# Full-height operands for the expert-bias matmul of the last phase, and the final gamma multiply shared between two engines

A Trainium2 kernel in raw Bass, reviewed for correctness before it was run.

## The reference

~~~python
import numpy as np
import jax
import jax.numpy as jnp
def _softmax(x, axis=-1):
    return jax.nn.softmax(x, axis=axis)
def _gelu(x):
    return jax.nn.gelu(x, approximate=True)
def _silu(x):
    return jax.nn.silu(x)
def _sigmoid(x):
    return jax.nn.sigmoid(x)
def _layernorm(x, axis=-1, eps=1e-05):
    m = jnp.mean(x, axis=axis, keepdims=True)
    v = jnp.var(x, axis=axis, keepdims=True)
    return (x - m) / jnp.sqrt(v + eps)
def _scatter_add(tgt, idx, src, axis=0):
    return tgt.at[idx].add(src)
def _segment_sum(src, seg, n):
    return jax.ops.segment_sum(src, seg, n)
kernel_name = 'mk_xattn_ffn_d1_seqx_r8_ffca9c'
def setup_inputs(seed: int=0):
    np.random.seed(seed)
    _w = jnp.asarray
    def _rec_inputs():
        import jax
        import jax.numpy as jnp
        _rk = jax.random.key(seed)
        x = -0.0002928 + 1 * jax.random.normal(jax.random.fold_in(_rk, 1), (128, 64, 128), jnp.float32)
        _lenS = 64 - jax.random.randint(jax.random.fold_in(_rk, 7), (128,), 0, max(1, 64 // 4) + 1, jnp.int32)
        _lenS2 = 64 - jax.random.randint(jax.random.fold_in(_rk, 8), (128,), 0, max(1, 64 // 4) + 1, jnp.int32)
        _ctx_1024P = jax.random.normal(jax.random.fold_in(_rk, 11), (128, 16, 128), jnp.float32)
        _ctx_1024c = jax.random.dirichlet(jax.random.fold_in(_rk, 511), 0.3 * jnp.ones((16,), jnp.float32), (128, 64))
        _ctx_1024t = jnp.einsum('bsk,bkd->bsd', _ctx_1024c, _ctx_1024P)
        _ctx_1024t = _ctx_1024t * jax.lax.rsqrt(jnp.mean(jnp.square(_ctx_1024t)) + 1e-12) * 0.953939
        ctx_1024 = -1.39393e-06 + 0.999914 * (_ctx_1024t + 0.3 * jax.random.normal(jax.random.fold_in(_rk, 611), (128, 64, 128), jnp.float32))
        return (x, ctx_1024)
    x, ctx_1024 = _rec_inputs()
    def _L0_xattn_setup():
        import jax, jax.numpy as jnp
        import numpy as np
        B, S, D, H = (2, 256, 128, 16)
        HD = D // H
        SCALE = HD ** (-0.5)
        NEG = -1000000000.0
        key = jax.random.key(seed)
        ks = jax.random.split(key, 7)
        w_std = 1.0 / np.sqrt(D)
        return {'query': jax.random.normal(ks[0], (B, S, D), dtype=jnp.float32), 'key': jax.random.normal(ks[1], (B, S, D), dtype=jnp.float32), 'value': jax.random.normal(ks[2], (B, S, D), dtype=jnp.float32), 'Wq': jax.random.normal(ks[3], (D, D), dtype=jnp.float32) * w_std, 'Wk': jax.random.normal(ks[4], (D, D), dtype=jnp.float32) * w_std, 'Wv': jax.random.normal(ks[5], (D, D), dtype=jnp.float32) * w_std, 'Wo': jax.random.normal(ks[6], (D, D), dtype=jnp.float32) * w_std}
    _L0_xattn_all = _L0_xattn_setup()
    _L0_xattn_in = {k: v for k, v in _L0_xattn_all.items() if k in ('Wq', 'Wk', 'Wv', 'Wo')}
    del _L0_xattn_all
    def _L0_ffn_setup():
        import jax, jax.numpy as jnp
        import numpy as np
        B, S, D, F, E, TOP_K = (4, 256, 128, 512, 8, 2)
        LN_EPS = 1e-05
        key = jax.random.key(seed)
        ks = jax.random.split(key, 4)
        sc = lambda fan_in: 1.0 / np.sqrt(fan_in)
        return {'x': jax.random.normal(ks[0], (B, S, D), jnp.float32), 'W1': jax.random.normal(ks[1], (E, D, F), jnp.float32) * sc(D), 'b1': jnp.zeros((E, F), jnp.float32), 'W2': jax.random.normal(ks[2], (E, F, D), jnp.float32) * sc(F), 'b2': jnp.zeros((E, D), jnp.float32), 'Wr': jax.random.normal(ks[3], (D, E), jnp.float32) * sc(D), 'br': jnp.zeros((E,), jnp.float32), 'gamma': jnp.ones((D,), jnp.float32), 'beta': jnp.zeros((D,), jnp.float32)}
    _L0_ffn_all = _L0_ffn_setup()
    _L0_ffn_in = {k: v for k, v in _L0_ffn_all.items() if k in ('W1', 'b1', 'W2', 'b2', 'Wr', 'br', 'gamma', 'beta')}
    del _L0_ffn_all
    return {'x': x, 'ctx_1024': ctx_1024, 'L0_xattn_Wq': _L0_xattn_in['Wq'], 'L0_xattn_Wk': _L0_xattn_in['Wk'], 'L0_xattn_Wv': _L0_xattn_in['Wv'], 'L0_xattn_Wo': _L0_xattn_in['Wo'], 'L0_ffn_W1': _L0_ffn_in['W1'], 'L0_ffn_b1': _L0_ffn_in['b1'], 'L0_ffn_W2': _L0_ffn_in['W2'], 'L0_ffn_b2': _L0_ffn_in['b2'], 'L0_ffn_Wr': _L0_ffn_in['Wr'], 'L0_ffn_br': _L0_ffn_in['br'], 'L0_ffn_gamma': _L0_ffn_in['gamma'], 'L0_ffn_beta': _L0_ffn_in['beta']}
def reference(x, ctx_1024, L0_xattn_Wq, L0_xattn_Wk, L0_xattn_Wv, L0_xattn_Wo, L0_ffn_W1, L0_ffn_b1, L0_ffn_W2, L0_ffn_b2, L0_ffn_Wr, L0_ffn_br, L0_ffn_gamma, L0_ffn_beta):
    import jax
    import jax.numpy as jnp
    def _L0_xattn_ref(query, key, value, Wq, Wk, Wv, Wo):
        import jax, jax.numpy as jnp
        import numpy as np
        B, S, D, H = (2, 256, 128, 16)
        HD = D // H
        SCALE = HD ** (-0.5)
        NEG = -1000000000.0
        b, sq, d = query.shape
        sk = key.shape[1]
        q = (query @ Wq.T).reshape(b, sq, H, HD).transpose(0, 2, 1, 3)
        k = (key @ Wk.T).reshape(b, sk, H, HD).transpose(0, 2, 1, 3)
        v = (value @ Wv.T).reshape(b, sk, H, HD).transpose(0, 2, 1, 3)
        scores = jnp.einsum('bhqd,bhkd->bhqk', q, k) * SCALE
        causal = jnp.arange(sq)[:, None] >= jnp.arange(sk)[None, :]
        scores = jnp.where(causal[None, None], scores, NEG)
        attn = jax.nn.softmax(scores, axis=-1)
        out = jnp.einsum('bhqk,bhkd->bhqd', attn, v)
        out = out.transpose(0, 2, 1, 3).reshape(b, sq, d)
        return out @ Wo.T
    def _L0_ffn_ref(x, W1, b1, W2, b2, Wr, br, gamma, beta):
        import jax, jax.numpy as jnp
        import numpy as np
        B, S, D, F, E, TOP_K = (4, 256, 128, 512, 8, 2)
        LN_EPS = 1e-05
        b, s, d = x.shape
        e = Wr.shape[1]
        rw = jax.nn.softmax(x.mean(axis=1) @ Wr + br, axis=-1)
        x_flat = x.reshape(-1, d)
        rw_tok = jnp.repeat(rw, s, axis=0)
        tk_w, tk_i = jax.lax.top_k(rw_tok, TOP_K)
        tk_w = jax.nn.softmax(tk_w, axis=-1)
        h = jax.nn.gelu(jnp.einsum('nd,edf->enf', x_flat, W1) + b1[:, None, :], approximate=False)
        expert_out = jnp.einsum('enf,efd->end', h, W2) + b2[:, None, :]
        onehot = jax.nn.one_hot(tk_i, e, dtype=x.dtype)
        cw = jnp.einsum('nk,nke->ne', tk_w, onehot)
        out = jnp.einsum('ne,end->nd', cw, expert_out).reshape(b, s, d)
        y = out + x
        mu = y.mean(axis=-1, keepdims=True)
        var = y.var(axis=-1, keepdims=True)
        return (y - mu) / jnp.sqrt(var + LN_EPS) * gamma + beta
    x = x + _L0_xattn_ref(_layernorm(x, axis=-1), ctx_1024, ctx_1024, L0_xattn_Wq, L0_xattn_Wk, L0_xattn_Wv, L0_xattn_Wo)
    x = x + _L0_ffn_ref(_layernorm(x, axis=-1), L0_ffn_W1, L0_ffn_b1, L0_ffn_W2, L0_ffn_b2, L0_ffn_Wr, L0_ffn_br, L0_ffn_gamma, L0_ffn_beta)
    return x
_drawn_inputs = setup_inputs
def setup_inputs(seed=0):
    import zlib
    import numpy as np
    out = dict(_drawn_inputs(seed))
    spreads = {'L0_ffn_b1': (0.0, 0.372),
     'L0_ffn_b2': (0.0, 0.273),
     'L0_ffn_br': (0.0, 0.1),
     'L0_ffn_gamma': (1.0, 0.2),
     'L0_ffn_beta': (0.0, 0.1)}
    factors = {}
    for name, (base, spread) in spreads.items():
        noise = np.random.default_rng([zlib.crc32(name.encode()), seed]).standard_normal(out[name].shape)
        drawn = base * np.exp(spread * noise) if base else spread * noise
        out[name] = jnp.asarray(drawn.astype(out[name].dtype))
    for name, factor in factors.items():
        out[name] = (out[name] * factor).astype(out[name].dtype)
    return out
~~~

## The kernel before

This version passed the check below.

Parts that the change does not touch are left out, as marked.

~~~python
from contextlib import ExitStack
import numpy as np
import concourse.bass as bass
from concourse import mybir
F32 = mybir.dt.float32
F32R = mybir.dt.float32r
BF16 = mybir.dt.bfloat16
I32 = mybir.dt.int32
ALU = mybir.AluOpType
ACT = mybir.ActivationFunctionType
AX = mybir.AxisListType
NB, S, D = 128, 64, 128
H, HD = 16, 8
E, F = 8, 512
FC = F // 128
SCALE = HD ** -0.5
EPS = 1e-5
MASKED = -1e30
NT = NB // 2
NP = NT // 2
GB = 8
HALF = GB // 2 * S
MAXBLK = (2 * NB + (GB - 1) * E) // GB
SLOTS = (MAXBLK + 1) * GB
NOBATCH = NB
# ... lines 26 to 32 left out
def build(nc, x, ctxT, wq, wk, wv, wo, w1, b1, w2, b2, wr, br, gamma, beta, out):
    es = ExitStack()
    with es:
        def sb(name, shape, dt=F32):
            return es.enter_context(nc.sbuf_tensor(name, shape, dt))
        def sem(name):
            return es.enter_context(nc.semaphore(name))
        X = sb("x_res", [128, NT, D])
        ZT = sb("zT", [128, (NB + GB) * S])
        YT = sb("yT", [128, (NB + GB) * S])
        W1R = sb("w1_raw", [128, 2, F])
        W2R = sb("w2_raw", [128, 2, F])
        B1A = sb("b1_all", [128, E + 1, FC])
        B2A = sb("b2_all", [E, D])
        WR = sb("wr", [128, E])
        BR = sb("br", [128, E])
        GAM = sb("gamma_bc", [128, D])
        BET = sb("beta_bc", [128, D])
        WQ = sb("wq", [128, D])
        WK = sb("wk", [128, D])
        WV = sb("wv", [128, 2, D // 2])
        WO = sb("wo", [128, D])
        WOZ = sb("wo_half", [128, 2, D])
        ident = sb("ident", [128, 128])
        identb = sb("ident_bf", [128, 128], BF16)
        cmask = sb("causal_mask", [128, 8, S], BF16)
# ... lines 59 to 69 left out
        IOT = sb("iota_int", [128, SLOTS], I32)
        bcol = sb("batch_minus_filler", [128, 2])
        CT = sb("ctxT_pair", [128, 2, 256])
        XN = sb("xn", [128, 2, D])
        XK = sb("xnT_and_kT", [128, 512])
        QR = sb("q_by_row_group", [128, 2, 4, 4, S])
        KM = sb("k_by_head", [128, 2, 4, 4, S])
        VM = sb("v_blocks", [128, 2, 4, 8, 2, HD])
        SS = sb("scores_shifted", [128, 2, 512])
        PP = sb("probs", [128, 4, 512])
        PT = sb("probsT", [128, 2, 512])
        AT = sb("attnT", [128, 2, 2, 128])
        MX = sb("row_max", [128, 2, 8])
        SM = sb("row_sum", [128, 2, 8])
        RC = sb("row_sum_recip", [128, 2, 8])
# ... lines 85 to 92 left out
        ZZ = sb("z_pair", [128, 2, D])
        ZS = sb("z_sums", [128, NB])
        RL = sb("router", [128, 12, E])
        RV = sb("router_cols", [128, 16])
        CWT = sb("combine_T", [E, 128 + 24])
        NE1 = sb("expert_counts", [E, 4])
        NEI = sb("expert_counts_int", [E, 2], I32)
        NEB = sb("expert_blocks_bc", [E, 128])
        STI = sb("block_starts_int", [128, E + 1], I32)
        IDX = sb("slot_batch_int", [1, SLOTS], I32)
        OH = PP[:, 2:4, 0:SLOTS]
        OHF = PP[:, 1, 0:SLOTS]
        CW = sb("slot_weight", [128, SLOTS])
        XR = PP[:, 0:1, :].rearrange("p a (h t) -> p (a h) t", h=2)
        XGH = sb("gather_hi", [128, 2, HALF], F32R)
        XGL = sb("gather_lo", [128, 2, HALF], F32R)
        W1H = sb("w1_hi", [128, 2, F], F32R)
        W1L = sb("w1_lo", [128, 2, F], F32R)
        W2H = sb("w2_hi", [128, 2, F], F32R)
        W2L = sb("w2_lo", [128, 2, F], F32R)
        B1E = sb("b1_expert", [128, 2, FC])
        G = QR[:, :, :, :, :].rearrange("p a b c d -> p (a b c d)").rearrange("p (h c t) -> p h c t", h=2, c=FC)
        GH = sb("gelu_hi", [128, 2, FC, HALF], F32R)
        GL = sb("gelu_lo", [128, 2, FC, HALF], F32R)
        ST3 = sb("ln3_stats", [128, 4, 4, 6])
        MV3 = sb("ln3_mv", [128, 4, 4, 2])
        RS3 = sb("ln3_rstd", [128, 4, 4])
        NB3 = sb("ln3_shift", [128, 4, 4])
        CWX = ZT[0:E, 0:2048].rearrange("p (k t) -> p k t", k=4)
        YN = KM[:, :, :, :, :].rearrange("p a b c d -> p (a b c d)").rearrange("p (k m d) -> p k m d", k=4, m=4)
        bank = [es.enter_context(nc.psum_tensor(f"bank{n}", [128, 512], F32)) for n in range(8)]
        S_ps, T_ps, A_ps, J0, J1 = bank[0:2], bank[2:4], bank[4:6], bank[6], bank[7]
        d_w, d_x, d_late = sem("d_weights"), sem("d_x"), sem("d_late")
        d_out = [sem(f"d_out{k}") for k in range(4)]
        d_ex = [sem("d_experts_even"), sem("d_experts_odd")]
        d_ct = [sem("d_ctx_even"), sem("d_ctx_odd")]
        g_const, g_chain, v_setup, v_chain = sem("g_const"), sem("g_chain"), sem("v_setup"), sem("v_chain")
        p_s, v_max, v_sub, a_exp = sem("p_scores"), sem("v_max"), sem("v_shifted"), sem("a_exp")
        v_sum, v_rcp, g_norm = sem("v_sum"), sem("v_rcp"), sem("g_norm")
        p_t, a_pt, p_pv = sem("p_probsT"), sem("a_probsT"), sem("p_pv")
        a_at, p_w, v_x2, v_bn1, v_mv1, v_bn2, v_mv2 = (sem("a_attnT"), sem("p_wo"), sem("v_x2"), sem("v_bn1"),
                                                       sem("v_mv1"), sem("v_bn2"), sem("v_mv2"))
# ... lines 135 to 145 left out
        g_xr = sem("g_gather_last")
        a_hi, g_lo = sem("a_gather_hi"), sem("g_gather_lo")
        a_whi, g_w0, v_w, v_b1 = (sem("a_weights_hi"), sem("g_weights_0_split"), sem("v_weights_split"),
                                  sem("v_b1_expert"))
        v_wl = sem("v_weights_lo_part")
        p_begun = sem("p_expert_begun")
        p_h, a_g, a_gh, v_gh, v_gl, g_gl, p_o, v_c = (sem("p_hidden"), sem("a_gelu"), sem("a_gelu_hi"),
                                                      sem("v_gelu_hi"), sem("v_gelu_lo"), sem("g_gelu_lo"),
                                                      sem("p_ffn_out"), sem("v_combined"))
        p_y, v_bn3, v_mv3, g_eps3, g_rs3, v_nb3 = (sem("p_y"), sem("v_bn3"), sem("v_mv3"), sem("g_eps3"),
                                                   sem("g_rstd3"), sem("v_shift3"))
        v_bn3p, v_mv3p, a_ynp = sem("v_bn3_part"), sem("v_mv3_part"), sem("a_y_normed_part")
        a_cw = sem("a_token_weights")
        a_yn, g_gam, v_out = sem("a_y_normed"), sem("g_gamma"), sem("v_out")
        block = es.enter_context(nc.Block())
        def load_values(engine, cells, least, most, unchecked=None):
            return nc.values_load_multi_w_load_instructions(cells, engines=(engine,), min_val=least, max_val=most,
                                                            skip_runtime_bounds_check_because=unchecked)[1]
        def expert_bounds(engine, e2):
            return load_values(engine, STI[0:1, bass.ds(2 * e2, 3)], 0, MAXBLK)
        def half_batches(engine, g, half):
            return load_values(engine, IDX[0:1, bass.ds(8 * g + 4 * half, 4)], 0, NB + GB - 1,
                               "a batch or filler by the one-hots")
        def hidden_bank(half, c):
            return bank[c if half == 0 else (4, 5, 0, 1)[c]]
        @block.sync
        def _(sp):
# ... lines 173 to 176 left out
            def gather(g):
                for half in range(2):
                    b = half_batches(mybir.EngineType.SP, g, half)
                    sp.wait_ge(g_lo, 2 * g + (half + 1))
                    for k in range(3):
                        sp.dma_start(XR[:, half, S * k:S * k + S],
                                     ZT[:, bass.ds(b[k] * S, S)]).then_inc(d_xr[half], 16)
            def gather_experts(e2, more):
                bounds = expert_bounds(mybir.EngineType.SP, e2)
                for par in range(2):
# ... lines 187 to 191 left out
                    elif more:
                        settle(sp, v_setup)
                        sp.wait_ge(v_w, 2 * e2 + (par + 1))
                        load_expert(w1[bass.ds(2 * e2 + (par + 2), 1)].rearrange("o p f -> (o p) f"),
                                    w2[bass.ds(2 * e2 + (par + 2), 1)].rearrange("o f d -> (o f) d"), par)
                return bounds[2]
            xv = x.rearrange("(t p) d -> p t d", p=128)
            sp.dma_start(X[:, 0:4, :], xv[:, 0:4, :]).then_inc(d_x, 16)
            for w_sb, w_dram in ((WQ[:, :], wq), (WK[:, :], wk), (WV[:, :, :], wv), (WO[:, :], wo)):
                sp.dma_start(w_sb, w_dram).then_inc(d_w, 16)
            for p in range(2):
                sp.dma_start(CT[:, p, :], ctxT[:, 256 * p:256 * p + 256]).then_inc(d_ct[p], 16)
            for w_sb, w_dram in ((B1A[:, 0:E, :], b1), (B2A[:, :], b2), (WR[:, :], wr),
                                 (BR[:, :], br.partition_broadcast(128)),
                                 (GAM[:, :], gamma.partition_broadcast(128)),
                                 (BET[:, :], beta.partition_broadcast(128))):
                sp.dma_start(w_sb, w_dram).then_inc(d_late, 16)
            sp.wait_ge(d_x, 16)
            sp.dma_start(X[:, 4:8, :], xv[:, 4:8, :]).then_inc(d_x, 16)
            with sp.Fori(1, NP // 2 - 1) as i:
                sp.wait_ge(d_x, 16 * i + 16)
                sp.dma_start(X[:, bass.ds(i * 4 + 4, 4), :], xv[:, bass.ds(i * 4 + 4, 4), :]).then_inc(d_x, 16)
                for par in range(2):
                    sp.wait_ge(p_v, 2 * i + (par - 1))
                    sp.dma_start(CT[:, par, :], ctxT[:, bass.ds(i * 512 + par * 256, 256)]).then_inc(d_ct[par], 16)
            for par in range(2):
                sp.wait_ge(p_v, NP - 3 + par)
                sp.dma_start(CT[:, par, :], ctxT[:, 256 * (NP - 2 + par):256 * (NP - 1 + par)]).then_inc(d_ct[par], 16)
            for e in range(2):
                load_expert(w1[e], w2[e], e)
            sp.wait_ge(v_r, 6)
            sp.wait_ge(g_w0, 2)
            sp.wait_ge(a_zt, NP)
            with sp.Fori(0, E // 2 - 1) as e2:
                gather_experts(e2, True)
            gather(gather_experts(E // 2 - 1, False))
            for k in range(4):
                sp.nop().then_inc(d_out[k], 16)
            ov = out.rearrange("(t p) d -> p t d", p=128)
            with sp.Fori(0, 4) as o:
                for k in range(4):
                    sp.wait_ge(v_out, o * 4 + (k + 1))
                    sp.dma_start(ov[:, bass.ds(o * 16 + 4 * k, 4), :], YN[:, k, :, :]).then_inc(d_out[k], 16)
            for k in range(4):
                sp.wait_ge(d_out[k], 80)
        @block.tensor
        def _(pe):
            def prep_xk(P, par):
                ge(pe, a_xn, P + 1)
                ge(pe, a_q, P)
                for k in range(2):
                    nc.tensor.transpose(J0[:, 128 * k:128 * k + 128], XN[:, k, :], ident[:, :])
                nc.tensor.matmul(J0[:, 256:512], WK[:, :], CT[:, par, :], start=True, stop=True).then_inc(p_xk, 1)
            def prep_q(P):
                ge(pe, a_xk, P + 1)
                nc.tensor.matmul(J0[:, 0:256], WQ[:, :], XK[:, 0:256], start=True, stop=True).then_inc(p_q, 1)
            def prep_v(P, par, x2_before):
                ge(pe, v_x2, x2_before)
# ... lines 250 to 269 left out
            def turn(i, k):
                U = 8 * i + k
# ... lines 272 to 277 left out
            def attend(i, k):
# ... lines 279 to 284 left out
                for b in range(4):
                    mm = nc.tensor.matmul(A_ps[k // 2 % 2][32 * b:32 * b + 32, 128 * (k % 2):128 * (k % 2) + 128],
                                          VM[:, par, s, 2 * b:2 * b + 2, :, :].rearrange("p a b c -> p (a b c)"),
                                          PT[:, k % 2, 128 * b:128 * b + 128], start=True, stop=True)
                mm.then_inc(p_pv, 1)
            def project(T, t, z_before, v_before):
                ge(pe, a_at, T + 1)
# ... lines 292 to 307 left out
            def steps(i):
                static = isinstance(i, int)
                for u in range(8):
# ... lines 311 to 329 left out
                    if s == 3 and more:
                        prep_v(P + 1, (h + 1) % 2, 4 * i + 2 * h - 1)
            pe.wait_ge(g_const, 1)
            pe.wait_ge(v_setup, 1)
            pe.wait_ge(d_w, 64)
# ... lines 335 to 344 left out
            turn_z(NP - 1, NT)
            pe.wait_ge(d_late, 96)
            pe.wait_ge(v_zs, NP)
            pe.wait_ge(a_q, NP)
            nc.tensor.matmul(J0[:, 0:E], ZS[:, :], WR[:, :], start=True, stop=True).then_inc(p_r, 1)
            pe.wait_ge(v_r, 2)
            pe.wait_ge(a_zt, NP)
            nc.tensor.transpose(J1[0:E, 0:128], RL[:, CWR, :], ident[:, :])
            nc.tensor.matmul(A_ps[0][:, 0:E], before[:, :], RL[:, SEL, :], start=True, stop=True)
            nc.tensor.matmul(A_ps[1][0:E, 0:1], RL[:, SEL, :], ones[:, 0:1], start=True, stop=True).then_inc(p_r, 1)
            pe.wait_ge(v_r, 3)
            nc.tensor.matmul(J0[:, 0:E + 1], NEB[:, :], before[0:E, 0:E + 1], start=True, stop=True).then_inc(p_r, 1)
            pe.wait_ge(v_r, 4)
            nc.tensor.matmul(J0[0:1, 0:SLOTS], bcol[:, 0:1], OH[:, 0, :], start=True, stop=False)
            nc.tensor.matmul(J0[0:1, 0:SLOTS], bcol[:, 1:2], OHF, start=False, stop=True).then_inc(p_r, 1)
            pe.wait_ge(v_r, 5)
            nc.tensor.matmul(J1[:, 0:SLOTS], ones[:, :], OH[:, 1, :], start=True, stop=True).then_inc(p_r, 1)
            pe.nop().then_inc(p_h, 8)
            pe.nop().then_inc(p_o, 2)
            pe.wait_ge(v_r, 7)
            pe.wait_ge(g_w0, 2)
            with pe.Fori(0, E // 2) as e2:
                bounds = expert_bounds(mybir.EngineType.PE, e2)
                for par in range(2):
                    pe.wait_ge(v_w, 2 * e2 + (par + 1))
                    pe.nop().then_inc(p_begun, 1)
                    with pe.Fori(bounds[par], bounds[par + 1]) as g:
                        for half in range(2):
                            pe.wait_ge(g_lo, 2 * g + (half + 3))
                            for c in range(FC):
# ... lines 375 to 379 left out
                                nc.tensor.matmul(ps, W1L[:, par, cols], XGH[:, half, :],
                                                 start=False, stop=True).then_inc(p_h, 1)
                        for half in range(2):
                            pe.wait_ge(v_c, 8 * g + (4 * half + 4))
                            ps = bank[6 + half][:, 0:HALF]
                            for c in range(FC):
                                pe.wait_ge(g_gl if c < 2 else v_gl, 4 * g + (2 * half + c % 2 + 5))
                                cols = slice(128 * c, 128 * c + 128)
                                nc.tensor.matmul(ps, W2H[:, par, cols], GH[:, half, c, :], start=(c == 0), stop=False)
                                nc.tensor.matmul(ps, W2H[:, par, cols], GL[:, half, c, :], start=False, stop=False)
                                mm = nc.tensor.matmul(ps, W2L[:, par, cols], GH[:, half, c, :],
                                                      start=False, stop=(c == FC - 1))
                            mm.then_inc(p_o, 1)
            blocks = pe.value_load(STI[0:1, E:E + 1], min_val=1, max_val=MAXBLK)
            pe.wait_ge(v_c, 8 * blocks + 8)
            for n in range(NT // 4):
                k = n % 4
                ge(pe, a_yn, n - 3)
                ge(pe, a_cw, n + 1)
                for m in range(4):
                    t, ps = 4 * n + m, bank[k][:, 128 * m:128 * m + 128]
                    nc.tensor.matmul(ps, CWX[:, k, 128 * m:128 * m + 128], B2A[:, :], start=True, stop=False)
                    mm = nc.tensor.matmul(ps, YT[:, 128 * t:128 * t + 128], ident[:, :], start=False, stop=True)
                mm.then_inc(p_y, 1)
        @block.scalar
        def _(act):
            def prep_v(P, par):
                act.wait_ge(p_v, P + 1)
                ge(act, p_pv, 4 * P - 4)
                for j2 in range(2):
                    rows = slice(64 * j2, 64 * j2 + 64)
                    ins = nc.scalar.activation(VM[rows, par, :, :, j2, :].rearrange("p b g d -> p (b g) d"),
                                               J1[rows, 0:256].rearrange("p (n d) -> p n d", d=HD), ACT.Copy)
                    ins.then_inc(a_vh if j2 == 0 else a_v, 1)
# ... lines 414 to 439 left out
            def keep_z(P):
                act.wait_ge(p_zt, P + 1)
                nc.scalar.activation(ZT[:, bass.ds(P * 256, 256)], J1[:, 0:256], ACT.Copy).then_inc(a_zt, 1)
            def steps(i):
                static = isinstance(i, int)
                for u in range(8):
# ... lines 446 to 458 left out
                    if not static or 0 <= U - 3 < NB:
                        act.wait_ge(p_t, U - 2)
                        ge(act, p_pv, U - 4)
                        nc.scalar.activation(PT[:, (u - 3) % 2, :], T_ps[(u - 3) % 2][:, :],
                                             ACT.Copy).then_inc(a_pt, 1)
                    if s == 3 and (not static or P + 2 < NP):
                        norm1(P + 2)
                    if s == 0 and (not static or 0 <= P - 3 < NP):
                        norm2(P - 3)
                    if u % 2 == 1 and (not static or 0 <= U - 5 < NB):
                        t = (u - 5) // 2 % 2
                        act.wait_ge(p_pv, U - 3)
                        ge(act, p_w, 4 * i + (u // 2 - 3))
                        nc.scalar.activation(AT[:, t, :, :].rearrange("p b q -> p (b q)"),
# ... lines 473 to 497 left out
            split_hi(1, 0)
            act.wait_ge(g_const, 3)
            act.wait_ge(a_zt, NP)
            nc.scalar.activation(YT[:, :], ZT[:, :], ACT.Copy).then_inc(a_yt, 1)
            nc.scalar.activation(RV[:, 15:16], RV[:, 8:9], ACT.Gelu)
            act.nop().then_inc(a_g, 8)
# ... lines 504 to 511 left out
            with act.Fori(0, E // 2) as e2:
                bounds = expert_bounds(mybir.EngineType.Activation, e2)
                for par in range(2):
# ... lines 515 to 518 left out
                    with act.Fori(bounds[par], bounds[par + 1]) as g:
                        for half in range(2):
                            for c in range(FC):
                                ps, b1e = hidden_bank(half, c)[:, 0:HALF], B1E[:, par, c:c + 1]
                                act.wait_ge(p_h, 8 * g + (4 * half + c + 9))
                                if c == 0:
                                    act.wait_ge(p_o, 2 * g + (half + 1))
                                act.wait_ge(g_gl if c < 2 else v_gl, 4 * g + (2 * half + c % 2 + 1))
                                if c == 0:
                                    nc.scalar.activation(GH[:, half, c, :], ps, ACT.Gelu, bias=b1e).then_inc(a_gh, 1)
                                nc.scalar.activation(G[:, half, c, :], ps, ACT.Gelu, bias=b1e).then_inc(a_g, 1)
                        for half in range(2):
                            gather_hi(g + 1, half)
            def token_weights(n, k):
                nc.scalar.activation(CWX[:, k, :].rearrange("p (b q) -> p b q", q=S),
                                     CWT[:, bass.ds(8 * n, 8)].unsqueeze(2).to_broadcast([E, 8, S]),
                                     ACT.Copy).then_inc(a_cw, 1)
            blocks = load_values(mybir.EngineType.Activation, STI[0:1, E:E + 1], 1, MAXBLK)[0]
            act.wait_ge(v_c, 8 * blocks + 8)
            act.wait_ge(g_lo, 2 * blocks + 4)
            for k in range(3):
                token_weights(k, k)
            with act.Fori(0, 4) as o:
                for k in range(4):
                    token_weights(4 * o + (k + 3), (k + 3) % 4)
                    act.wait_ge(v_nb3, 4 * o + (k + 1))
                    act.wait_ge(d_out[k], 16 * o + 16)
                    for m in range(4):
                        nc.scalar.activation(YN[:, k, m, :], bank[k][:, 128 * m:128 * m + 128], ACT.Identity,
                                             bias=NB3[:, k, m:m + 1],
                                             scale=RS3[:, k, m:m + 1]).then_inc(a_yn if m == 3 else a_ynp, 1)
        @block.vector
        def _(dve):
# ... lines 552 to 569 left out
            def shift1(P):
                dve.wait_ge(g_rs1, P + 1)
                nc.vector.scalar_tensor_tensor(SH1[:, :], MV1[:, :, 0], -1.0, RS1[:, :],
                                               ALU.mult, ALU.mult).then_inc(v_sh1, 1)
            def shift2(P, h):
                dve.wait_ge(g_rs2, P + 1)
                nc.vector.scalar_tensor_tensor(SH2[:, :], MV2[:, 2 * h:2 * h + 2, 0], -1.0, RS2[:, :],
                                               ALU.mult, ALU.mult).then_inc(v_sh2, 1)
            def residual(T):
                xt = X[:, bass.ds(T, 1), :].rearrange("p o d -> p (o d)")
                dve.wait_ge(p_w, T + 1)
                nc.vector.tensor_tensor(xt, J1[:, 0:D], xt, ALU.add).then_inc(v_x2, 1)
            def stats2(T, k):
                xt = X[:, bass.ds(T, 1), :].rearrange("p o d -> p (o d)")
# ... lines 584 to 595 left out
            def steps(i):
                static = isinstance(i, int)
                for u in range(8):
# ... lines 599 to 607 left out
                    if now:
                        ps = S_ps[u % 2][:, :].rearrange("p (n k) -> p n k", k=S)
                        dve.wait_ge(p_s, U + 1)
                        nc.vector.reduce_max(MX[:, u % 2, :], ps, AX.X).then_inc(v_max, 1)
                    if before:
                        dve.wait_ge(a_exp, U)
# ... lines 614 to 636 left out
                    if s == 3 and (not static or 0 <= P - 2 < NP):
                        shift2(P - 2, h)
            dve.wait_ge(g_const, 1)
            link(nc.vector.tensor_reduce(jmask[:, :], grp8[:, :].rearrange("p (r j) -> p j r", j=4), AX.X, ALU.add))
            link(nc.vector.tensor_reduce(r2mask[:, :], grp16[:, :].rearrange("p (a b) -> p b a", b=2), AX.X, ALU.add))
            dve.wait_ge(d_w, 64)
            link(nc.vector.tensor_scalar(WOZ[:, 0, :], WO[:, :], r2mask[:, 0:1], None, ALU.mult))
            nc.vector.tensor_scalar(WOZ[:, 1, :], WO[:, :], r2mask[:, 1:2], None, ALU.mult).then_inc(v_setup, 1)
            nc.vector.memset(VM[:, :, :, :, :, :], 0.0).then_inc(v_setup, 1)
            nc.vector.memset(QR[:, :, :, :, :], 0.0).then_inc(v_setup, 1)
# ... lines 647 to 658 left out
            def pick(w, onehot, top, least):
# ... lines 660 to 664 left out
                link(nc.vector.tensor_scalar(RL[:, onehot, :], RL[:, CAND, :], RV[:, least:least + 1], None,
                                             ALU.is_equal))
            dve.wait_ge(g_const, 2)
            dve.wait_ge(p_r, 1)
            link(nc.vector.scalar_tensor_tensor(RL[:, LOGIT, :], J0[:, 0:E], 1.0 / S, BR[:, :], ALU.mult, ALU.add))
            link(nc.vector.reduce_max(RV[:, 0:1], RL[:, LOGIT, :], AX.X))
            nc.vector.tensor_scalar(RV[:, 1:2], RV[:, 0:1], -1.0, None, ALU.mult).then_inc(v_r, 1)
            dve.wait_ge(a_r, 1)
            link(nc.vector.reduce_sum(RV[:, 2:3], RL[:, EXPW, :], AX.X))
# ... lines 674 to 685 left out
            link(nc.vector.scalar_tensor_tensor(RL[:, CWR, :], RL[:, PICK2, :], RV[:, 12:13], RL[:, TIE, :],
                                                ALU.mult, ALU.add))
            nc.vector.tensor_tensor(RL[:, SEL, :], RL[:, PICK1, :], RL[:, PICK2, :], ALU.add).then_inc(v_r, 1)
            dve.wait_ge(p_r, 2)
            link(nc.vector.tensor_scalar(NEI[:, 0:1], A_ps[1][0:E, 0:1], float(GB - 1), None, ALU.add))
# ... lines 691 to 693 left out
            link(nc.vector.tensor_copy(CWT[:, 0:128], J1[0:E, 0:128]))
            nc.vector.tensor_scalar(NEB[:, :], ones[0:E, :], NE1[:, 0:1], None, ALU.mult).then_inc(v_r, 1)
            dve.wait_ge(p_r, 3)
            link(nc.vector.tensor_copy(STI[:, :], J0[:, 0:E + 1]))
# ... lines 698 to 704 left out
            link(nc.vector.tensor_tensor(OH[:, 0, :], OH[:, 0, :], OH[:, 1, :], ALU.add))
            nc.vector.tensor_tensor(OHF, OH[:, 0, :], iota_f[:, :], ALU.mult).then_inc(v_r, 1)
            nc.vector.scalar_tensor_tensor(OH[:, 1, :], OH[:, 1, :], RV[:, 12:13], CW[:, :],
                                           ALU.mult, ALU.add).then_inc(v_r, 1)
            dve.wait_ge(p_r, 4)
            nc.vector.scalar_tensor_tensor(IDX[:, :], J0[0:1, 0:SLOTS], float(NOBATCH), iota_f[0:1, :],
                                           ALU.add, ALU.add).then_inc(v_r, 1)
            dve.wait_ge(v_r, 6)
            dve.wait_ge(p_r, 5)
# ... lines 714 to 716 left out
            dve.nop().then_inc(v_w, 1)
            nc.vector.tensor_copy(B1E[:, 0, :], B1A[:, 0, :]).then_inc(v_b1, 1)
            dve.wait_ge(a_yt, 1)
            dve.wait_ge(v_r, 7)
            with dve.Fori(0, E // 2) as e2:
                bounds = expert_bounds(mybir.EngineType.DVE, e2)
                for par in range(2):
# ... lines 724 to 732 left out
                    with dve.Fori(bounds[par], bounds[par + 1]) as g:
# ... lines 734 to 744 left out
                        for half in range(2):
                            dve.wait_ge(p_o, 2 * g + (half + 3))
                            dve.wait_ge(v_c, 8 * g + (4 * half + 8))
                            for k in range(4):
                                yt = YT[:, bass.ds(b[half][k] * S, S)]
                                nc.vector.scalar_tensor_tensor(
                                    yt, bank[6 + half][:, S * k:S * k + S], CW[:, bass.ds(8 * g + (4 * half + k), 1)],
                                    yt, ALU.mult, ALU.add).then_inc(v_c, 1)
            def stats3(o, c):
                k = c % 4
# ... lines 755 to 758 left out
                settle(dve, v_setup)
                dve.wait_ge(v_bn3, 4 * o + (c + 1))
                for m in range(4):
                    nc.vector.bn_aggr(MV3[:, k, m, :], ST3[:, k, m, :]).then_inc(v_mv3 if m == 3 else v_mv3p, 1)
            def shift3(o, c):
                k = c % 4
                dve.wait_ge(g_rs3, 4 * o + (c + 1))
                nc.vector.scalar_tensor_tensor(NB3[:, k, :], MV3[:, k, :, 0], -1.0, RS3[:, k, :],
                                               ALU.mult, ALU.mult).then_inc(v_nb3, 1)
            def finish(o, c):
                k = c % 4
                dve.wait_ge(g_gam, 4 * o + (c + 1))
                nc.vector.tensor_tensor(YN[:, k, :, :], YN[:, k, :, :], X[:, bass.ds(16 * o + 4 * c, 4), :],
                                        ALU.add).then_inc(v_out, 1)
            dve.wait_ge(g_xb, NP)
            for c in range(4):
                stats3(0, c)
                if c >= 1:
                    shift3(0, c - 1)
                if c >= 2:
                    finish(0, c - 2)
            with dve.Fori(1, 4) as o:
                for c in range(4):
                    stats3(o, c)
                    shift3(o, c - 1)
                    finish(o, c - 2)
            shift3(3, 3)
            finish(3, 2)
            finish(3, 3)
        @block.gpsimd
        def _(pool):
            chain = [0]
            def link(ins):
                chain[0] += 1
                ins.then_inc(g_chain, 1)
                pool.wait_ge(g_chain, chain[0])
            def keep(t, op, base, pattern, mult, fill=0.0):
                link(nc.gpsimd.affine_select(out=t, in_=t, compare_op=op, fill=fill, base=base, pattern=pattern,
                                             channel_multiplier=mult))
            for t, v in ((ident[:, :], 0.0), (cmask[:, :, :], 0.0), (grp8[:, :], 1.0), (grp16[:, :], 1.0),
                         (minus_half[:, :], -0.5), (eps[:, :], EPS)):
                link(nc.gpsimd.memset(t, v))
            keep(ident[:, :], ALU.not_equal, 0, [[-1, 128]], 1, 1.0)
            link(nc.gpsimd.tensor_copy(identb[:, :], ident[:, :]))
            for q0 in (0, 64):
                keep(cmask[q0:q0 + 64, :, :], ALU.is_ge, 0, [[0, 8], [-1, S]], 1, MASKED)
            keep(grp8[:, :], ALU.is_ge, 0, [[-8, 16]], 1)
            keep(grp8[:, :], ALU.is_ge, 7, [[8, 16]], -1)
            keep(grp16[:, :], ALU.is_ge, 0, [[-16, 8]], 1)
            keep(grp16[:, :], ALU.is_ge, 15, [[16, 8]], -1)
            pool.nop().then_inc(g_const, 1)
            def rstd(mv, rs, eps_sem, rs_sem, n):
                nc.gpsimd.tensor_tensor(rs, mv, eps[:, 0:rs.shape[-1]], ALU.add).then_inc(eps_sem, 1)
                pool.wait_ge(eps_sem, n)
                nc.gpsimd.tensor_tensor(rs, rs, minus_half[:, 0:rs.shape[-1]], ALU.pow).then_inc(rs_sem, 1)
            def rstd1(P):
                pool.wait_ge(v_mv1, 2 * P + 2)
# ... lines 816 to 830 left out
            def x_plus_beta(P, tile):
                pool.wait_ge(a_z, P + 1)
                xp = X[:, bass.ds(tile, 2), :]
                nc.gpsimd.tensor_tensor(xp, xp, BET[:, :].unsqueeze(1).to_broadcast([128, 2, D]),
                                        ALU.add).then_inc(g_xb, 1)
            def steps(i):
                static = isinstance(i, int)
                for u in range(8):
# ... lines 839 to 842 left out
                    if not static or 0 <= U - 1 < NB:
# ... lines 844 to 846 left out
                        nc.gpsimd.tensor_tensor(pp, pp, RC[:, k % 2, :].unsqueeze(2).to_broadcast([128, 8, S]),
                                                ALU.mult).then_inc(g_norm, 1)
                    if s == 0 and (not static or 0 <= P - 4 < NP):
                        x_plus_beta(P - 4, 4 * i + (2 * h - 8))
# ... lines 851 to 863 left out
            link(nc.gpsimd.tensor_copy(iota_e[:, :], IOT[:, 0:E]))
            link(nc.gpsimd.iota(IOT[:, 0:1], pattern=[[0, 1]], base=-NOBATCH, channel_multiplier=1))
            link(nc.gpsimd.tensor_copy(bcol[:, 0:1], IOT[:, 0:1]))
            link(nc.gpsimd.memset(bcol[:, 1:2], -1.0))
            link(nc.gpsimd.iota(IOT[:, :], pattern=[[0, SLOTS // GB], [1, GB]], base=0, channel_multiplier=0))
            link(nc.gpsimd.tensor_copy(iota_f[:, :], IOT[:, :]))
            pool.nop().then_inc(g_const, 1)
            pool.wait_ge(d_late, 96)
            steps(0)
            steps(1)
            with pool.Fori(2, NB // 8 - 1) as i:
                steps(i)
            steps(NB // 8 - 1)
            steps(NB // 8)
            x_plus_beta(NP - 2, NT - 4)
            x_plus_beta(NP - 1, NT - 2)
            for t in (ZT[:, NB * S:], B1A[:, E, :], CWT[:, 128:]):
                link(nc.gpsimd.memset(t, 0.0))
            pool.nop().then_inc(g_const, 1)
            pool.wait_ge(a_whi, 2)
            nc.gpsimd.tensor_tensor(W1L[:, 0, :], W1R[:, 0, :], W1H[:, 0, :], ALU.subtract).then_inc(g_w0, 1)
            nc.gpsimd.tensor_tensor(W2L[:, 0, :], W2R[:, 0, :], W2H[:, 0, :], ALU.subtract).then_inc(g_w0, 1)
            pool.nop().then_inc(g_lo, 2)
            pool.nop().then_inc(g_gl, 4)
            def gather_lo(g, half):
                pool.wait_ge(a_hi, 2 * g + (half + 1))
                nc.gpsimd.tensor_tensor(XGL[:, half, :], XR[:, half, :], XGH[:, half, :],
                                        ALU.subtract).then_inc(g_lo, 1)
            def gather_last(g, half):
                b = pool.value_load(IDX[0:1, bass.ds(8 * g + (4 * half + 3), 1)], min_val=0, max_val=NB + GB - 1)
                nc.gpsimd.tensor_copy(XR[:, half, 3 * S:4 * S], ZT[:, bass.ds(b * S, S)]).then_inc(g_xr, 1)
            pool.wait_ge(v_r, 6)
            pool.wait_ge(a_zt, NP)
# ... lines 897 to 901 left out
            with pool.Fori(0, blocks) as g:
                for half in range(2):
                    pool.wait_ge(p_o, 2 * g + (half + 1))
                    for c in range(2):
                        if c == 0:
                            pool.wait_ge(a_g, 8 * g + (4 * half + 9))
                        else:
                            pool.wait_ge(v_gh, 6 * g + (3 * half + 1))
                        nc.gpsimd.tensor_tensor(GL[:, half, c, :], G[:, half, c, :], GH[:, half, c, :],
                                                ALU.subtract).then_inc(g_gl, 1)
                    gather_last(g + 1, half)
                for half in range(2):
                    gather_lo(g + 1, half)
            def rstd3(o, c):
                pool.wait_ge(v_mv3, 4 * o + (c + 1))
                rstd(MV3[:, c % 4, :, 1], RS3[:, c % 4, :], g_eps3, g_rs3, 4 * o + (c + 1))
            def scale3(o, c):
                yn = YN[:, c % 4, :, :]
                pool.wait_ge(a_yn, 4 * o + (c + 1))
                nc.gpsimd.tensor_tensor(yn, yn, GAM[:, :].unsqueeze(1).to_broadcast([128, 4, D]),
                                        ALU.mult).then_inc(g_gam, 1)
            for c in range(4):
                rstd3(0, c)
                if c >= 1:
                    scale3(0, c - 1)
            with pool.Fori(1, 4) as o:
                for c in range(4):
                    rstd3(o, c)
                    scale3(o, c - 1)
            scale3(3, 3)
def kernel(**inputs):
    import concourse.bacc as bacc
# ... lines 934 to 957 left out
    args = {k: nc.dram_tensor("in_" + k, v.shape, F32, kind="ExternalInput").ap() for k, v in arrays.items()}
    out = nc.dram_tensor("out", (NB * S, D), F32, kind="ExternalOutput").ap()
# ... lines 960 to 963 left out
~~~

## The change

The output phase adds the combine-weighted expert bias with a matmul. The change makes it contract over all 128 partitions: `B2A` and the token-weight operand `CWX` become full-height with zeros below the `E` live rows, and `CWX` moves from `ZT` into the attention buffers `SS` and `PT`, which are free by then. GpSimd clears those buffers after attention, and the `b2` load waits until its tile has been cleared. The gamma multiply is also split, with GpSimd scaling three of each chunk's four tiles and VectorE scaling the fourth before it adds the residual.

~~~diff
--- before.py
+++ after.py
@@ -42,9 +42,9 @@
         YT = sb("yT", [128, (NB + GB) * S])
         W1R = sb("w1_raw", [128, 2, F])
         W2R = sb("w2_raw", [128, 2, F])
         B1A = sb("b1_all", [128, E + 1, FC])
-        B2A = sb("b2_all", [E, D])
+        B2A = sb("b2_all", [128, D])
         WR = sb("wr", [128, E])
         BR = sb("br", [128, E])
         GAM = sb("gamma_bc", [128, D])
         BET = sb("beta_bc", [128, D])
@@ -117,9 +117,9 @@
         ST3 = sb("ln3_stats", [128, 4, 4, 6])
         MV3 = sb("ln3_mv", [128, 4, 4, 2])
         RS3 = sb("ln3_rstd", [128, 4, 4])
         NB3 = sb("ln3_shift", [128, 4, 4])
-        CWX = ZT[0:E, 0:2048].rearrange("p (k t) -> p k t", k=4)
+        CWX = [SS[:, 0, :], SS[:, 1, :], PT[:, 0, :], PT[:, 1, :]]
         YN = KM[:, :, :, :, :].rearrange("p a b c d -> p (a b c d)").rearrange("p (k m d) -> p k m d", k=4, m=4)
         bank = [es.enter_context(nc.psum_tensor(f"bank{n}", [128, 512], F32)) for n in range(8)]
         S_ps, T_ps, A_ps, J0, J1 = bank[0:2], bank[2:4], bank[4:6], bank[6], bank[7]
         d_w, d_x, d_late = sem("d_weights"), sem("d_x"), sem("d_late")
@@ -154,8 +154,9 @@
                                                       sem("p_ffn_out"), sem("v_combined"))
         p_y, v_bn3, v_mv3, g_eps3, g_rs3, v_nb3 = (sem("p_y"), sem("v_bn3"), sem("v_mv3"), sem("g_eps3"),
                                                    sem("g_rstd3"), sem("v_shift3"))
         v_bn3p, v_mv3p, a_ynp = sem("v_bn3_part"), sem("v_mv3_part"), sem("a_y_normed_part")
+        v_gam, v_outp = sem("v_gamma"), sem("v_out_part")
         a_cw = sem("a_token_weights")
         a_yn, g_gam, v_out = sem("a_y_normed"), sem("g_gamma"), sem("v_out")
         block = es.enter_context(nc.Block())
         def load_values(engine, cells, least, most, unchecked=None):
@@ -200,15 +201,17 @@
             for w_sb, w_dram in ((WQ[:, :], wq), (WK[:, :], wk), (WV[:, :, :], wv), (WO[:, :], wo)):
                 sp.dma_start(w_sb, w_dram).then_inc(d_w, 16)
             for p in range(2):
                 sp.dma_start(CT[:, p, :], ctxT[:, 256 * p:256 * p + 256]).then_inc(d_ct[p], 16)
-            for w_sb, w_dram in ((B1A[:, 0:E, :], b1), (B2A[:, :], b2), (WR[:, :], wr),
+            for w_sb, w_dram in ((B1A[:, 0:E, :], b1), (WR[:, :], wr),
                                  (BR[:, :], br.partition_broadcast(128)),
                                  (GAM[:, :], gamma.partition_broadcast(128)),
                                  (BET[:, :], beta.partition_broadcast(128))):
                 sp.dma_start(w_sb, w_dram).then_inc(d_late, 16)
             sp.wait_ge(d_x, 16)
             sp.dma_start(X[:, 4:8, :], xv[:, 4:8, :]).then_inc(d_x, 16)
+            sp.wait_ge(g_const, 1)
+            sp.dma_start(B2A[0:E, :], b2).then_inc(d_late, 16)
             with sp.Fori(1, NP // 2 - 1) as i:
                 sp.wait_ge(d_x, 16 * i + 16)
                 sp.dma_start(X[:, bass.ds(i * 4 + 4, 4), :], xv[:, bass.ds(i * 4 + 4, 4), :]).then_inc(d_x, 16)
                 for par in range(2):
@@ -397,9 +400,9 @@
                 ge(pe, a_yn, n - 3)
                 ge(pe, a_cw, n + 1)
                 for m in range(4):
                     t, ps = 4 * n + m, bank[k][:, 128 * m:128 * m + 128]
-                    nc.tensor.matmul(ps, CWX[:, k, 128 * m:128 * m + 128], B2A[:, :], start=True, stop=False)
+                    nc.tensor.matmul(ps, CWX[k][:, 128 * m:128 * m + 128], B2A[:, :], start=True, stop=False)
                     mm = nc.tensor.matmul(ps, YT[:, 128 * t:128 * t + 128], ident[:, :], start=False, stop=True)
                 mm.then_inc(p_y, 1)
         @block.scalar
         def _(act):
@@ -529,9 +532,9 @@
                                 nc.scalar.activation(G[:, half, c, :], ps, ACT.Gelu, bias=b1e).then_inc(a_g, 1)
                         for half in range(2):
                             gather_hi(g + 1, half)
             def token_weights(n, k):
-                nc.scalar.activation(CWX[:, k, :].rearrange("p (b q) -> p b q", q=S),
+                nc.scalar.activation(CWX[k][0:E, :].rearrange("p (b q) -> p b q", q=S),
                                      CWT[:, bass.ds(8 * n, 8)].unsqueeze(2).to_broadcast([E, 8, S]),
                                      ACT.Copy).then_inc(a_cw, 1)
             blocks = load_values(mybir.EngineType.Activation, STI[0:1, E:E + 1], 1, MAXBLK)[0]
             act.wait_ge(v_c, 8 * blocks + 8)
@@ -767,10 +770,14 @@
                                                ALU.mult, ALU.mult).then_inc(v_nb3, 1)
             def finish(o, c):
                 k = c % 4
                 dve.wait_ge(g_gam, 4 * o + (c + 1))
-                nc.vector.tensor_tensor(YN[:, k, :, :], YN[:, k, :, :], X[:, bass.ds(16 * o + 4 * c, 4), :],
-                                        ALU.add).then_inc(v_out, 1)
+                nc.vector.tensor_tensor(YN[:, k, 3, :], YN[:, k, 3, :], GAM[:, :], ALU.mult).then_inc(v_gam, 1)
+                nc.vector.tensor_tensor(YN[:, k, 0:3, :], YN[:, k, 0:3, :], X[:, bass.ds(16 * o + 4 * c, 3), :],
+                                        ALU.add).then_inc(v_outp, 1)
+                dve.wait_ge(v_gam, 4 * o + (c + 1))
+                nc.vector.tensor_tensor(YN[:, k, 3:4, :], YN[:, k, 3:4, :],
+                                        X[:, bass.ds(16 * o + (4 * c + 3), 1), :], ALU.add).then_inc(v_out, 1)
             dve.wait_ge(g_xb, NP)
             for c in range(4):
                 stats3(0, c)
                 if c >= 1:
@@ -795,9 +802,10 @@
             def keep(t, op, base, pattern, mult, fill=0.0):
                 link(nc.gpsimd.affine_select(out=t, in_=t, compare_op=op, fill=fill, base=base, pattern=pattern,
                                              channel_multiplier=mult))
             for t, v in ((ident[:, :], 0.0), (cmask[:, :, :], 0.0), (grp8[:, :], 1.0), (grp16[:, :], 1.0),
-                         (minus_half[:, :], -0.5), (eps[:, :], EPS)):
+                         (minus_half[:, :], -0.5), (eps[:, :], EPS),
+                         (B2A[:, :], 0.0)):
                 link(nc.gpsimd.memset(t, v))
             keep(ident[:, :], ALU.not_equal, 0, [[-1, 128]], 1, 1.0)
             link(nc.gpsimd.tensor_copy(identb[:, :], ident[:, :]))
             for q0 in (0, 64):
@@ -876,9 +884,11 @@
             steps(NB // 8 - 1)
             steps(NB // 8)
             x_plus_beta(NP - 2, NT - 4)
             x_plus_beta(NP - 1, NT - 2)
-            for t in (ZT[:, NB * S:], B1A[:, E, :], CWT[:, 128:]):
+            pool.wait_ge(a_pt, NB)
+            pool.wait_ge(p_pv, NB)
+            for t in (ZT[:, NB * S:], B1A[:, E, :], CWT[:, 128:], SS[:, :, :], PT[:, :, :]):
                 link(nc.gpsimd.memset(t, 0.0))
             pool.nop().then_inc(g_const, 1)
             pool.wait_ge(a_whi, 2)
             nc.gpsimd.tensor_tensor(W1L[:, 0, :], W1R[:, 0, :], W1H[:, 0, :], ALU.subtract).then_inc(g_w0, 1)
@@ -915,11 +925,11 @@
             def rstd3(o, c):
                 pool.wait_ge(v_mv3, 4 * o + (c + 1))
                 rstd(MV3[:, c % 4, :, 1], RS3[:, c % 4, :], g_eps3, g_rs3, 4 * o + (c + 1))
             def scale3(o, c):
-                yn = YN[:, c % 4, :, :]
+                yn = YN[:, c % 4, 0:3, :]
                 pool.wait_ge(a_yn, 4 * o + (c + 1))
-                nc.gpsimd.tensor_tensor(yn, yn, GAM[:, :].unsqueeze(1).to_broadcast([128, 4, D]),
+                nc.gpsimd.tensor_tensor(yn, yn, GAM[:, :].unsqueeze(1).to_broadcast([128, 3, D]),
                                         ALU.mult).then_inc(g_gam, 1)
             for c in range(4):
                 rstd3(0, c)
                 if c >= 1:
~~~

## The check

The check is the build for the chip, then a run in the instruction-level simulator with its race detector on. The run must end, and the outputs must be finite and agree with the reference within bounds. The ways it can end:

A. it passes
B. a data race: two accesses to the same memory (SBUF, PSUM or DRAM) that nothing orders, a PSUM bank conflict among them
C. a semaphore race: a wait that different increments can meet, or an increment or clear that is not ordered with a wait and can change what the wait sees
D. deadlock or hang: instructions wait on each other for ever, whether the build finds the cycle, the simulator stops, or the run times out
E. NaN or inf turns up in an output or on the way
F. wrong values: finite, but they differ from the reference by more than the check allows
G. a read of memory that was never written or still holds another tile's data, or an access out of bounds
H. the build refuses the kernel: no space, an operand or instruction that the hardware rules do not allow, or a check of the builder such as low-precision accumulation
I. the chip stops the program with an error

## The review, before the run

**`SS` and `PT` as `CWX`.** This reuse deserves the least trust, because the old attention traffic must be finished before the clear.
- `PT` is written by ScalarE (`a_pt`) and read by the `attend` matmuls (`p_pv`). Each semaphore gets one increment per batch, so both totals are `NB` = 128.
- The new `pool.wait_ge(a_pt, NB)` and `pool.wait_ge(p_pv, NB)` therefore cover the last write and the last read.
- No wait names `SS`, but the chain closes. The final `p_pv` follows `a_pt`, `p_t`, `g_norm` and `a_exp`, and `a_exp` is the last reader of the shifted scores. GpSimd's own normalise step already depended on that chain.
- No cycle arises. At this point GpSimd has passed `x_plus_beta(NP - 1, ...)`, which waits for `a_z` at `NP`, beyond the last attention product.
- The visible aliases use `PP`, `QR` and `KM`, not `SS` or `PT`. Some router lines are hidden, and a scratch use of `SS` there would be the remaining risk.

**Zeros before the token weights.** The memsets go through `link`, which waits for each to complete before the third `g_const` increment. ScalarE executes `act.wait_ge(g_const, 3)` long before `token_weights`. PE waits for `a_cw`, so it is ordered after both the zeros and rows `0:E`.

**Slot reuse in `CWX`.** `token_weights(4 * o + (k + 3), (k + 3) % 4)` overwrites chunk 4o+k-1. In the previous step ScalarE waited for `v_nb3` at 4o+k, which follows `p_y` for that chunk. For chunk 4 into slot 0, `v_nb3 >= 1` has already been met. The three initial fills use fresh slots. `CWT` reaches 8·18+8 = 152 columns, exactly its width.

**`B2A`.** The memset is linked and precedes the first `g_const` increment. SP runs `sp.wait_ge(g_const, 1)` before loading `B2A[0:E, :]`. GpSimd's setup up to that increment needs nothing from SP, so this wait cannot deadlock. `d_late` still totals 6·16 = 96: five early loads plus this one. PE and GpSimd wait for the full 96, so no partial count is relied on.

**Matmul values.** Rows 8 to 127 are zero in both fp32 operands, so neither NaN nor a stale score can enter. The output is the same 128 columns, and the `start`/`stop` pairing per region is unchanged.

**Split gamma.** ScalarE's `a_yn` orders GpSimd, whose `g_gam` orders VectorE. So VectorE's multiply of tile 3 follows ScalarE's write by transitivity, although GpSimd no longer touches that tile.
- `GAM` was loaded under `d_late`, and VectorE is after it through `p_r`.
- The in-place add on tile 3 has its own `dve.wait_ge(v_gam, 4 * o + (c + 1))`. The Trainium skill, "VectorE: DVE Perf Modes", says the pipeline drain does not make a same-engine read-after-write safe, so this wait is needed and present.
- Counts: `finish` runs 16 times in chunk order. At o=1, c=-2 the slot is 2 and the wait is 3, which is correct for chunk 2.

**Store of the three-tile add.** It increments `v_outp`, which nobody waits on. SP waits for `v_out`, from a later VectorE instruction. The passing version already relies on this in-order completion with `v_mv3p`/`v_mv3` and `a_ynp`/`a_yn`. ScalarE's next write to the slot waits for `d_out[k]`.

**Indices and shapes.** At o=1, c=-2 the adds read X tiles 8 to 10, then tile 16-5 = 11. At o=3, c=3 the last tile is 63. The slices `[128, 3, 128]` and `[128, 1, 128]` agree on both sides, and GpSimd's broadcast is `[128, 3, D]`.

**Space and build rules.** A tile of `E` partitions already reserves its bytes on every partition, so `B2A` costs no more column space. `CWX` is still an alias. The two extra semaphores leave the kernel below the 256 on the core, of which some are reserved. Operands start at partition 0, GpSimd touches no PSUM, and dtypes stay fp32.

**Numerics.** The same fp32 multiply runs on another engine for a quarter of the tiles.

Chances: A 0.91, B 0.03, C 0.01, D 0.01, E 0.01, F 0.01, G 0.005, H 0.01, I 0.005.

Forecast: A

## The result

The version passed the check.

## Which parts matter

Each of these was run through the same check:

- the change without its part at lines 204 to 211 (from `for w_sb, w_dram in ((B1A[:, 0:E, :], b1), (B2A[:, :], b2), (WR[:, :],`) of the kernel before: was refused by the build ("AssertionError: in_.size() = 1024, out.size() = 16384 in_.shape = (8, 128), out.shape = (128, 128) /   line 968, in kernel: build(nc, **args, out=out) /   line 172, in build: @block.sync")
- the change without its part at lines 771 to 799 (from `nc.vector.tensor_tensor(YN[:, k, :, :], YN[:, k, :, :], X[:, bass.ds(1`) of the kernel before: read memory that it had not written, or went out of bounds ("RuntimeError: Attempt to read data for sbuf tensor b2_all (id: 12) accessed memory that's partially uninitialized")

## Why

**`B2A` rows 8 to 127.** The new matmul reads `B2A[:, :]` on all 128 partitions, but `b2` fills only `B2A[0:E, :]`. The added `(B2A[:, :], 0.0)` in the memset list supplies the rest.
- A run decides this. Without the part at lines 771 to 799, which drops both that memset and the new `finish`, the simulator reported that the read of "b2_all" was "partially uninitialized". The tensor it names ties the failure to the memset.
- The same run says nothing about `finish`, because it stopped on that read first.

**Order of the memset and the load.** The memset goes through `link`, which waits for it on `g_chain`. Then comes `pool.nop().then_inc(g_const, 1)`. SP runs `sp.wait_ge(g_const, 1)` before it loads `B2A[0:E, :]`.
- Leaving the load at its old place, even with the right slice, would leave two writes of rows 0 to 7 unordered (not run).
- The run without this part only showed the shape refusal: 8 rows of source against 128 of destination.
- Waiting for a `g_const` of 3 would deadlock (not run). GpSimd meets `pool.wait_ge(d_late, 96)` before its third increment, and the `b2` load supplies the last 16 of those 96.

**`CWX` in `SS` and `PT`.** GpSimd clears them after `pool.wait_ge(a_pt, NB)` and `pool.wait_ge(p_pv, NB)`. With one increment per batch, 128 covers the last write and the last read of `PT`. The last reader of `SS` lies upstream of the last `p_pv`, through the exponent, the normalise step and the transpose.
- ScalarE passes `act.wait_ge(g_const, 3)` before `token_weights`, and PE waits for `a_cw`. So PE reads after both the zeros and the live rows.
- Dropping the two waits would leave ordering to `x_plus_beta`'s wait on `a_z`, which also lies behind the last attention product. Whether the race detector would accept that was not run.
- `B2A` is zero in rows 8 to 127, so finite leftovers in `CWX` would be multiplied by zero. Whether the clear is needed for the values is not settled.

**Slot reuse.** After the first step, which fills a fresh slot, step (o, k) of ScalarE's output loop overwrites the slot of chunk 4o+k-1. The step before waited for `v_nb3` at 4o+k, which is that chunk's own count, and `v_nb3` follows `p_y`. Filling one chunk further ahead would overwrite an operand PE may still read (not run).

**Split gamma.** `scale3` covers tiles 0 to 2, and `finish` covers tile 3. `g_gam` follows `a_yn`, so VectorE's multiply comes after ScalarE's write of tile 3. The add on tile 3 waits for `v_gam` at `4 * o + (c + 1)`.
- `finish` runs twice before the loop, 12 times in it and twice after, so 16 increments meet waits 1 to 16 in order. The first call in the loop has o=1, c=-2: slot 2, wait 3, X tiles 8 to 11.
- Without the `v_gam` wait, the add would read what the instruction just before the three-tile add wrote, with no semaphore between (not run).
- Reverting only `finish` would leave tile 3 without gamma (not run).

**Counts.** `d_late` still totals 6 × 16 = 96, with five early loads and one later.

## On a chip

SP stores all four tiles after `v_out` alone, while the three-tile add signals `v_outp`, which nobody waits for; that the earlier add has landed by then rests on VectorE completing in order, and no chip run above tests it. The Trainium skill, "VectorE: DVE Perf Modes", says the drain between VectorE instructions is not a data-visibility fence, so this place is the one to watch. The older pair `v_mv3p` and `v_mv3` relies on the same thing in the code.

## The review in hindsight

The forecast was right. The deciding step was "The memset is linked and precedes the first `g_const` increment", together with the wait in front of the `B2A[0:E, :]` load. One run with a part left out fails on an uninitialised read of that very tensor, so writing the added rows was essential.

The review gave the least trust to the reuse of `SS` and `PT`. Its chain from `p_pv` back to `a_exp` fits the printed code, which leaves some of the links out, and the passing run agrees. No run above leaves that part out, so its importance was not tested.

The line on matmul values is right, but one distinction can be added to it. The zeros in `B2A` stand in for memory never written, while those in `CWX` replace finite attention data that `B2A` already multiplies by zero.

## What to carry to other kernels

When an operand is widened to all partitions, check that every added row is written before the read: the run without the `B2A` clear failed on exactly such rows. A load whose source holds only the live rows must then name only those rows, since a run with the full-height destination was refused for its shape. Order the clear before the load with a semaphore, and check that the clearing engine does not itself wait on that load before it signals the clear. When a VectorE instruction reads what a recent one wrote, look for a semaphore wait, since the Trainium skill, "VectorE: DVE Perf Modes", measured stale reads between consecutive instructions without one; in those measurements one VectorE instruction in between also removed them.
